# A graph layer followed by masked multi-head attention, each layer-normalised

A Trainium2 kernel in Tile, and a series of changes to it. Each change is traced through the code, then its result is given.

For every batch the kernel forms a graph layer (two weight products, a sum over neighbours, a bias scaled by degree, a layer norm) and then masked attention with an output projection and a second norm. `unshifted_path` walks the batches in groups of two: while group `g` is in attention, the `Layer0` objects `first` and `second` prepare batches `b1` and `b2`, and `b3` and `b3 + 1` are loaded. The tensor engine multiplies operands cut into head, low and diff parts, with weight parts fetched by `bring` into a ring of `factor` slots, and the scalar and vector engines empty the PSUM banks and share the remaining arithmetic with GpSimd. Most instructions pass through `in_order`, which keeps them in the order of the code, while semaphores derived from tile accesses and slot releases order the engines against each other. The totals in `rtot` and `etot` feed a final test against `LIMIT`.

## The inputs

The reference program's inputs, by name, type and shape:

~~~text
x: float32 [64, 256, 512]
adj: int32 [256, 256]
L0_gnn_W: float32 [512, 1024]
L0_gnn_b: float32 [512]
L1_gnn_Wq: float32 [512, 512]
L1_gnn_bq: float32 [512]
L1_gnn_Wk: float32 [512, 512]
L1_gnn_bk: float32 [512]
L1_gnn_Wv: float32 [512, 512]
L1_gnn_bv: float32 [512]
L1_gnn_Wo: float32 [512, 512]
L1_gnn_bo: float32 [512]
~~~

## The kernel

This version passes the check below. Parts that the changes do not touch are left out, as marked.

~~~python
from contextlib import ExitStack
import concourse.bass as bass
import concourse.tile as tile
from concourse import mybir
from concourse.masks import make_identity
from concourse._compat import with_exitstack
F32 = mybir.dt.float32
F32R = mybir.dt.float32r
I32 = mybir.dt.int32
AF = mybir.ActivationFunctionType
ALU = mybir.AluOpType
AX = mybir.AxisListType
PSUM = bass.MemoryType.PSUM
P = 128
EPS = 1e-5
MASK = -3e38
LIMIT = 1e25
def load_weights(nc, pool, w, name):
    t = pool.tile([P, w.shape[0] // P, w.shape[1]], F32, tag=name, name=name)
    nc.scalar.dma_start(out=t, in_=w.rearrange("(c p) o -> p c o", p=P))
    return t
def transposed_graph(nc, a, aT, ident, pool, tag="tr"):
    NT = a.shape[1]
    for jc in range(NT):
        pt = pool.tile([P, 512], F32, tag=tag, name="pt_a")
# ... lines 26 to 28 left out
def layernorm(nc, small, mhalf, t):
    st = small.tile([P, 6], F32, tag="st", name="st")
    nc.vector.bn_stats(st, t)
    mv = small.tile([P, 2], F32, tag="mv", name="mv")
    nc.vector.bn_aggr(mv, st)
    ve = small.tile([P, 1], F32, tag="ve", name="ve")
    nc.vector.tensor_scalar(ve, mv[:, 1:2], EPS, None, ALU.add)
    rstd = small.tile([P, 1], F32, tag="rstd", name="rstd")
    nc.gpsimd.tensor_tensor(rstd, ve, mhalf, ALU.pow)
    nc.vector.tensor_scalar(t, t, mv[:, 0:1], rstd, ALU.subtract, ALU.mult)
def general_path(tc, x, adj, wiT, wjT, b0, wqT, bq, wkT, bk, wvT, bv, woT, bo, out):
    nc = tc.nc
    B, N, D = x.shape
    NT, NC, DH = N // P, D // P, 64
    with ExitStack() as ctx:
        const = ctx.enter_context(tc.tile_pool(name="g_const", bufs=1))
        work = ctx.enter_context(tc.tile_pool(name="g_work", bufs=1))
        small = ctx.enter_context(tc.tile_pool(name="g_small", bufs=2))
        psum = ctx.enter_context(tc.tile_pool(name="g_psum", bufs=2, space=PSUM))
        ident = const.tile([P, P], F32, name="g_ident")
        make_identity(nc, ident)
        mhalf = const.tile([P, 1], F32, name="g_mhalf")
# ... lines 51 to 55 left out
        for n, b in (("b0", b0), ("bv", bv), ("bo", bo)):
            bias[n] = const.tile([P, D], F32, name="g_" + n)
            nc.sync.dma_start(out=bias[n], in_=b.to_broadcast([P, D]))
        for n, b in (("bq", bq), ("bk", bk)):
            bias[n] = const.tile([P, NC], F32, name="g_" + n)
            nc.sync.dma_start(out=bias[n], in_=b)
        adj_i = const.tile([P, NT, N], I32, name="g_adj")
        nc.sync.dma_start(out=adj_i, in_=adj.rearrange("(t p) j -> p t j", p=P))
        a = const.tile([P, NT, N], F32, name="g_a")
        nc.vector.tensor_copy(a, adj_i)
        aT = const.tile([P, NT, N], F32, name="g_aT")
        transposed_graph(nc, a, aT, ident, psum)
        deg = const.tile([P, NT], F32, name="g_deg")
        nc.vector.tensor_reduce(deg, a, AX.X, ALU.add)
        maskb = const.tile([P, NT, N], F32, name="g_maskb")
        nc.vector.tensor_scalar(maskb, a, 0.0, MASK, ALU.is_equal, ALU.mult)
        with tc.For_i(0, B, 1) as i:
            xb = work.tile([P, NT, D], F32, tag="x", name="g_x")
            nc.sync.dma_start(out=xb, in_=x[bass.ds(i, 1)].rearrange("b (t p) d -> p (b t) d", p=P))
            xd = work.tile([P, NT, D], F32, tag="xd", name="g_xd")
            for t in range(NT):
                nc.vector.tensor_scalar(xd[:, t, :], xb[:, t, :], deg[:, t:t + 1], None, ALU.mult)
            def transposed(src, name):
                dst = work.tile([P, NC, N], F32, tag=name, name=name)
                for c in range(NC):
                    pt = psum.tile([P, 512], F32, tag="tr", name="g_pt")
                    for t in range(NT):
                        nc.tensor.transpose(pt[:, t * P:(t + 1) * P], src[:, t, c * P:(c + 1) * P], ident)
                    nc.scalar.copy(dst[:, c, :], pt[:, :N])
                return dst
            xdT = transposed(xd, "g_xdT")
            axT = work.tile([P, NC, N], F32, tag="axT", name="g_axT")
            for c in range(NC):
                pa = psum.tile([P, 512], F32, tag="mm", name="g_pa")
# ... lines 90 to 93 left out
            h = work.tile([P, NT, D], F32, tag="h", name="g_h")
            for t in range(NT):
                ts = slice(t * P, (t + 1) * P)
                po = psum.tile([P, 512], F32, tag="mm", name="g_po")
# ... lines 98 to 106 left out
            qT = work.tile([P, NC, N], F32, tag="qT", name="g_qT")
            kT = work.tile([P, NC, N], F32, tag="kT", name="g_kT")
            for dst, w, b in ((qT, wq_sb, bias["bq"]), (kT, wk_sb, bias["bk"])):
                for oc in range(NC):
                    pq = psum.tile([P, 512], F32, tag="mm", name="g_pq")
# ... lines 112 to 115 left out
            v = work.tile([P, NT, D], F32, tag="v", name="g_v")
            for t in range(NT):
                pv = psum.tile([P, 512], F32, tag="mm", name="g_pv")
# ... lines 119 to 122 left out
            aoT = work.tile([P, NC, N], F32, tag="aoT", name="g_aoT")
            for hd in range(2 * NC):
                pr, j = divmod(hd, 2)
                rows = slice(j * DH, (j + 1) * DH)
                ps = psum.tile([P, NT, N], F32, tag="sc", name="g_ps")
# ... lines 128 to 130 left out
                pe = work.tile([P, NT, N], F32, tag="pe", name="g_pe")
                nc.vector.scalar_tensor_tensor(pe, ps, 0.125, maskb, ALU.mult, ALU.add)
                nmax = small.tile([P, NT], F32, tag="nmax", name="g_nmax")
                nc.vector.tensor_reduce(nmax, pe, AX.X, ALU.max, negate=True)
                nc.vector.tensor_scalar(nmax, nmax, -MASK / 3, None, ALU.min)
                sums = small.tile([P, NT], F32, tag="sums", name="g_sums")
# ... lines 137 to 139 left out
                rs = small.tile([P, NT], F32, tag="rs", name="g_rs")
# ... lines 141 to 143 left out
                pT = work.tile([P, NT, N], F32, tag="pT", name="g_pT")
                for kc in range(NT):
                    pt = psum.tile([P, 512], F32, tag="tr", name="g_pt")
# ... lines 147 to 149 left out
                pav = psum.tile([P, 512], F32, tag="mm", name="g_pav")
# ... lines 151 to 154 left out
            for t in range(NT):
                po = psum.tile([P, 512], F32, tag="mm", name="g_po")
# ... lines 157 to 182 left out
):
    nc = tc.nc
    keep = ctx.enter_context(tc.tile_pool(name="keep", bufs=1))
    flag = keep.tile([P, 1], I32, name="flag")
# ... lines 187 to 191 left out
def unshifted_path(ctx, tc, flag, x, adj, wiT, wjT, b0, wqT, bq, wkT, bk, wvT, bv, woT, bo, out):
    nc = tc.nc
    B, N, D = x.shape
    NT = N // P
    NC = D // P
    DH = 64
    R = 32
    NB = 2
    NG = B // NB
    H = D // 2
    SLOTS = NB * NC // 2
    QSCALE = 0.125
    RING = 7
    UP, DOWN, LIFT = 1 + 2.0 ** -12, 1 - 2.0 ** -13, 2.0 ** 12
    assert NT == 2 and NC == 4
    const = ctx.enter_context(tc.tile_pool(name="const", bufs=1))
    p1 = ctx.enter_context(tc.tile_pool(name="p1", bufs=1))
    p2 = ctx.enter_context(tc.tile_pool(name="p2", bufs=2))
    p3 = ctx.enter_context(tc.tile_pool(name="p3", bufs=3))
    p5 = ctx.enter_context(tc.tile_pool(name="p5", bufs=5))
    stream = ctx.enter_context(tc.tile_pool(name="stream", bufs=RING))
    small = ctx.enter_context(tc.tile_pool(name="small", bufs=3))
    brief = ctx.enter_context(tc.tile_pool(name="brief", bufs=2))
    dram = ctx.enter_context(tc.tile_pool(name="dram", bufs=1, space=bass.MemoryType.DRAM))
    ps_s = ctx.enter_context(tc.tile_pool(name="ps_s", bufs=2, space=PSUM))
    ps_v = ctx.enter_context(tc.tile_pool(name="ps_v", bufs=1, space=PSUM))
    ps_m = ctx.enter_context(tc.tile_pool(name="ps_m", bufs=3, space=PSUM))
    def bank(name):
        return ps_m.tile([P, 512], F32, tag="mm", name=name)
    def score_banks(name):
        return ps_s.tile([P, 2, 512], F32, tag="sc", name=name)
    def score_bank(name):
        return score_banks(name)[:, 0, :]
    def value_bank(name):
        return ps_v.tile([P, 512], F32, tag="av", name=name)
    def in_order(ins):
        tc.keep_in_program_order(ins)
    def anywhere(ins):
        pass
    def matmul(*args, **kw):
        in_order(nc.tensor.matmul(*args, **kw))
    def transpose(*args):
        in_order(nc.tensor.transpose(*args))
    xh = {}
    def load_x(b):
        if b < B:
            xh[b] = p5.tile([P, NT, D], F32, tag="xh", name="xh")
            in_order(nc.sync.dma_start(out=xh[b], in_=x[b].rearrange("(t p) d -> p t d", p=P)))
    b_bc = p1.tile([P, D], F32, tag="spread", name="b_bc")
    xB, hB = {}, {}
    def load_xB(b):
        if b < B:
            xB[b] = p1.tile([P, N // R, P], F32, tag="xB", name="xB")
            for q in range(D // P):
                in_order(nc.sync.dma_start(out=xB[b][q * R:(q + 1) * R],
                                           in_=x[b][:, q * P:(q + 1) * P].rearrange("(r a) n -> r a n", r=R)))
    load_xB(0)
    factors = []
    raw_j = [p1.tile([P, 2, D], F32, tag=t, name="raw") for t in ("xhead", "xlow")]
    raw_i = [p1.tile([P, 2, D], F32, tag=t, name="raw") for t in ("xdiff", f"wj{NC - 1}")]
    adj_i = p2.tile([P, NT, N], I32, tag="pe", name="adj_i")
    for w, raw in ((wjT, raw_j), (wiT, raw_i)):
        for h in range(2):
            in_order(nc.sync.dma_start(out=raw[h], in_=w.rearrange("(p h c) o -> p h c o", h=2, c=2)[:, h]))
    xT, xP, hP, qT, kT, vv, aoT, aoP = ({} for _ in range(8))
    ident = p1.tile([P, P], F32, tag="unused", name="ident")
    make_identity(nc, ident)
    mhalf = const.tile([P, 1], F32, name="mhalf")
    nc.gpsimd.memset(mhalf, -0.5)
    ones = const.tile([P, P], F32, name="ones")
    nc.gpsimd.memset(ones, 1.0)
    rtot = const.tile([P, B, NC // 2], F32, name="rtot")
    etot = const.tile([P, B, NC], F32, name="etot")
    graph = const.tile([P, NT, N], F32R, name="graph")
    maskT = const.tile([P, NT, N], F32, name="maskT")
    degb = const.tile([P, NT, D], F32, name="degb")
    a = p2.tile([P, NT, N], F32, tag="pe", name="a")
    aT = p2.tile([P, NT, N], F32, tag="pk", name="aT")
    deg = const.tile([P, NT], F32, tag="deg", name="deg")
    deg_up = const.tile([P, NT], F32, tag="deg_up", name="deg_up")
# ... lines 272 to 282 left out
    inexact = const.tile([P, 1], F32, name="inexact")
    def check_graph():
        exact = p2.tile([P, NT, N], F32, tag="hF", name="exact")
# ... lines 286 to 288 left out
    def degree_bias():
        for t in range(NT):
            in_order(nc.scalar.activation(degb[:, t, :], b_bc, AF.Identity, scale=deg[:, t:t + 1]))
    def add_bias(b):
        in_order(nc.gpsimd.tensor_tensor(xh[b], xh[b], degb, ALU.add))
    def load_bias(b, name):
        t = const.tile([P, NC], F32, tag=name, name=name)
        in_order(nc.sync.dma_start(out=t, in_=b))
        return t
    def channels(q):
        half, j = divmod(q, 2)
        return slice(j * DH + half * R, j * DH + (half + 1) * R)
# ... lines 301 to 322 left out
    bv_t = const.tile([P, NC], F32, tag="bvt", name="bv_t")
    bo_bc = const.tile([P, D], F32, name="bo_bc")
    weights = {"wq": wqT, "wk": wkT, "wv": wvT, "wo": woT}
    kept = {name: dram.tile([NC, P, 3, D], F32, tag=name, name=name) for name in (*weights, "wi")}
    raws = {"wi": raw_i, "wj": raw_j}
    def load_raw(name, tiles):
        n = NC // len(tiles)
        for i, t in enumerate(tiles):
            if name == "wo":
                load_wo(t, n * i)
            else:
                w = weights[name].rearrange("(p c) o -> p c o", p=P)
                in_order(nc.sync.dma_start(out=t, in_=w[:, n * i:n * (i + 1), :]))
        raws[name] = tiles
    def raw_tile(tag):
        return [p1.tile([P, NC, D], F32, tag=tag, name="raw")]
# ... lines 339 to 343 left out
    def spread_value_bias():
        spread = bias["wide"] = p1.tile([P, NC, P], F32, tag="spread", name="spread")
        in_order(nc.vector.tensor_copy(spread, bv_t.unsqueeze(2).to_broadcast([P, NC, P])))
    bias = {}
    queue = []
    coming = []
    started, lows = [], []
    def bring(several=1, left=1):
        for _ in range(several):
            if queue:
                name, j, first = queue.pop(0)
                f = stream.tile([P, 3, D], F32R, tag="factor", name="factor")
                coming.append(f)
                if first:
                    begin_make(f, name, j)
                    end_makes(left)
                else:
                    end_makes()
                    in_order(nc.scalar.dma_start(out=f.bitcast(F32), in_=kept[name][j]))
    def cut(f):
        return [f[:, i, :].rearrange("p (c o) -> p c o", c=NC) for i in range(3)]
    def begin_make(f, name, j):
        head, lift, diff = cut(f)
        low = lows.pop() if lows else p2.tile([P, NC, P], F32, tag="hF", name="low")
        for cs, raw in pieces(name, j):
            in_order(nc.scalar.activation(head[:, cs], raw, AF.Identity, scale=DOWN))
        for cs, raw in pieces(name, j):
            in_order(nc.gpsimd.tensor_tensor(low[:, cs], raw, head[:, cs].bitcast(F32), ALU.subtract))
        started.append((f, low, name, j))
    def end_makes(left=0):
        while len(started) > left:
            f, low, name, j = started.pop(0)
            head, lift, diff = cut(f)
            in_order(nc.scalar.activation(lift, low, AF.Identity, scale=LIFT))
            in_order(nc.vector.scalar_tensor_tensor(diff, low, LIFT, head.bitcast(F32), ALU.mult, ALU.subtract))
            if name != "wj":
                in_order(nc.sync.dma_start(out=kept[name][j], in_=f.bitcast(F32)))
    def make_first(name, j):
        f = p1.tile([P, 3, D], F32R, tag=f"wj{j if name == 'wj' else j % 2}", name="factor")
        if name == "wj":
            factors.append(f)
        begin_make(f, name, j)
        end_makes(1)
    def fold_value_bias():
        pb = bank("pb")
        for c in range(NC):
            matmul(pb, bias["wide"][:, c], raws["wo"][c][:, 0, :], start=(c == 0), stop=(c == NC - 1))
        in_order(nc.vector.tensor_add(bo_bc, pb, bo_bc))
    def norm_stats(t, order=anywhere):
        st = brief.tile([P, 6], F32, tag="st", name="st")
        order(nc.vector.bn_stats(st, t))
        mv = brief.tile([P, 2], F32, tag="mv", name="mv")
        order(nc.vector.bn_aggr(mv, st))
        ve = brief.tile([P, 1], F32, tag="ve", name="ve")
        order(nc.vector.tensor_scalar(ve, mv[:, 1:2], EPS, None, ALU.add))
        below = small.tile([P, 1], F32, tag="below", name="below")
        order(nc.vector.tensor_scalar(below, mv[:, 0:1], -1.0, None, ALU.mult))
        rstd = small.tile([P, 1], F32, tag="rstd", name="rstd")
        order(nc.gpsimd.tensor_tensor(rstd, ve, mhalf, ALU.pow))
        return below, rstd
    def norm_apply(t, below, rstd, order=anywhere):
        shift = small.tile([P, 1], F32, tag="shift", name="shift")
        order(nc.scalar.activation(shift, below, AF.Identity, scale=rstd))
        order(nc.scalar.activation(t, t, AF.Identity, bias=shift, scale=rstd))
    def norm(t, order=anywhere):
        norm_apply(t, *norm_stats(t, order), order)
    def transposed(dst, blocks):
        in_order(nc.vector.transpose(dst.rearrange("p c (n a) -> p a c n", n=R),
                                     blocks.rearrange("p a (r c) -> p a c r", c=NC)))
    def turn_x(b, tag="xT"):
        if b < B:
            xT[b] = p1.tile([P, NC, N], F32, tag=tag, name="xT")
            transposed(xT[b], xB.pop(b))
    def x_head(b):
        if b < B:
            xP[b] = [p1.tile([P, NC, N], F32R, tag="hA" if b % NB else "xhead", name="x_head"), None, None]
            split_head(xP[b], xT[b])
    def x_diff(b):
        if b < B:
            xP[b][2] = p1.tile([P, NC, N], F32R, tag="hD" if b % NB else "xdiff", name="x_diff")
            split_diff(xP[b], xT[b])
    def x_low(b):
        if b < B:
            xP[b][1] = p1.tile([P, NC, N], F32R, tag="hL" if b % NB else "xlow", name="x_low")
            split_low(xP[b], xT[b], nc.gpsimd)
    def x_least(b):
        if b < B:
            xP[b][2] = p1.tile([P, NC, N], F32R, tag="xdiff", name="x_diff")
            in_order(nc.scalar.activation(xP[b][2], xP[b][0].bitcast(F32), AF.Identity, scale=UP - 1))
    def x_less_low(b):
        if b < B:
            d = xP[b][2]
            in_order(nc.gpsimd.tensor_tensor(d, d.bitcast(F32), xP[b][1].bitcast(F32), ALU.subtract))
    class Layer0:
        def __init__(self, b, plain=False):
            self.b, self.plain, self.streamed = b, plain, None
            self.banks, self.stats, self.mj, self.hi, self.lo = {}, {}, {}, {}, {}
        def times(self, side, t, which=(0, 1, 2), kind="M"):
# ... lines 442 to 444 left out
            X, Y = self.banks[side, t]
# ... lines 446 to 450 left out
            for n in which:
                for c in range(NC):
                    rows_of_product((X, Y), xP[self.b], t, parts[c], c, (n,))
        def graph_half(self, t, which=(0, 1, 2)):
            self.times("j", t, which)
        def take_x(self, t):
            m = self.mj[t] = p3.tile([P, D], F32, tag="mj", name="mj")
            in_order(nc.scalar.activation(m, self.banks["j", t][0], AF.Identity, scale=1.0 if self.plain else UP))
        def take_y(self, t):
            if not self.plain:
                in_order(nc.vector.tensor_add(self.mj[t], self.banks["j", t][1], self.mj[t]))
        def take(self, t):
            self.take_x(t)
            self.take_y(t)
        def cut_up(self, t):
            m = self.mj.pop(t)
            self.hi[t] = p2.tile([P, D], F32R, tag="hi", name="hi")
            self.lo[t] = p3.tile([P, D], F32R, tag="mj", name="lo")
            in_order(nc.scalar.copy(self.hi[t], m))
            in_order(nc.vector.tensor_tensor(self.lo[t], m, self.hi[t].bitcast(F32), ALU.subtract))
        def own_half(self, t, which=(0, 1, 2), kind="M"):
            self.times("i", t, which if len(which) == 1 else (0, 2, 1), kind)
            if len(which) > 1 or which[0] == 2:
                self.add_own(t)
# ... lines 475 to 479 left out
        def neighbours(self):
            self.pa = score_banks("pa")
            for n, (part, j) in enumerate((part, j) for part in (self.hi, self.lo) for j in (1, 0)):
                for i in (1, 0):
                    matmul(self.pa[:, i, :], graph[:, j, i * P:(i + 1) * P], part[j],
                           start=(n == 0), stop=(n == 2 * NT - 1))
        def add(self, t):
            r = xh[self.b][:, t, :]
            in_order(nc.vector.tensor_add(r, self.pa[:, t, :], r))
        def stat(self, t):
            self.stats[t] = norm_stats(xh[self.b][:, t, :], in_order)
        def give(self, t):
            norm_apply(xh[self.b][:, t, :], *self.stats[t], in_order)
    def direct_steps(b):
        k = {}
        stats = {}
        def left(t, h):
            return xT[b][:, 2 * h:2 * h + 2, t * P:(t + 1) * P]
        def graph_half(h):
            if h == 0:
                k["mj"] = score_banks("po")
            for t in (1, 0):
                for c in range(2):
                    matmul(k["mj"][:, t, :], left(t, h)[:, c, :], raw_j[h][:, c, :],
                           start=(h == 0 and c == 0), stop=(h == 1 and c == 1))
        def own_half(t):
            k["mi", t] = bank("po")
            for h in range(2):
                for c in range(2):
                    matmul(k["mi", t], left(t, h)[:, c, :], raw_i[h][:, c, :], start=(h == 0 and c == 0),
                           stop=(h == 1 and c == 1))
        def halves(t):
            if t == 1:
                k["hi"] = {i: p2.tile([P, D], F32R, tag="hi", name="hi") for i in (1, 0)}
                k["lo"] = {i: p3.tile([P, D], F32R, tag="mj", name="lo") for i in (1, 0)}
            in_order(nc.scalar.copy(k["hi"][t], k["mj"][:, t, :]))
            in_order(nc.vector.tensor_tensor(k["lo"][t], k["mj"][:, t, :], k["hi"][t].bitcast(F32), ALU.subtract))
        def add_own(t):
            r = xh[b][:, t, :]
            in_order(nc.vector.scalar_tensor_tensor(r, k["mi", t], deg[:, t:t + 1], r, ALU.mult, ALU.add))
        def neighbours():
            k["pa"] = score_banks("pa")
            for n, (part, j) in enumerate((part, j) for part in ("hi", "lo") for j in (1, 0)):
                for i in (1, 0):
                    matmul(k["pa"][:, i, :], graph[:, j, i * P:(i + 1) * P], k[part][j],
                           start=(n == 0), stop=(n == 2 * NT - 1))
        def add(t):
            r = xh[b][:, t, :]
            in_order(nc.vector.tensor_add(r, k["pa"][:, t, :], r))
        def stat(t):
            stats[t] = norm_stats(xh[b][:, t, :], in_order)
        def give(t):
            norm_apply(xh[b][:, t, :], *stats[t], in_order)
        return graph_half, own_half, halves, add_own, neighbours, add, stat, give
    def three(tags):
        return [p1.tile([P, NC, NB * N], F32R, tag=t, name=t) for t in tags]
    def new_h(g):
        hP[g] = three(("hA", "hL", "hD"))
    def split_head(parts, src):
        in_order(nc.scalar.activation(parts[0], src, AF.Identity, scale=DOWN))
    def split_diff(parts, src):
        in_order(nc.vector.scalar_tensor_tensor(parts[2], parts[0].bitcast(F32), UP, src, ALU.mult, ALU.subtract))
    def split_low(parts, src, engine):
        in_order(engine.tensor_tensor(parts[1], src, parts[0].bitcast(F32), ALU.subtract))
    def split_three(parts, src, engine):
# ... lines 545 to 547 left out
    def cut_parts(parts, cs, cols):
        return [m if m is None else m[:, cs, cols] for m in parts]
    h_cols = {}
    def send_h(b, t):
        i = b % NB
        if t == 1:
            h_cols[b] = dram.tile([NT, D // P, P, P], F32, tag=f"h{i}", name="h_cols")
        in_order(nc.sync.dma_start(out=h_cols[b][t].rearrange("q p n -> p q n"),
                                   in_=xh[b][:, t, :].rearrange("p (q n) -> p q n", n=P)))
    def fetch_h(b, t):
        hB[b, t] = p1.tile([P, P // R, P], F32, tag=f"hB{t}", name="hB")
        in_order(nc.sync.dma_start(out=hB[b, t].rearrange("p a n -> p (a n)"),
                                   in_=h_cols[b][t].rearrange("q (r a) n -> (q r) (a n)", r=R)))
    def turn_h(b, t):
        g, i = divmod(b, NB)
        if i == 0 and t == 1:
            new_h(g)
        hF = p2.tile([P, NC, P], F32, tag="hF", name="hF")
        transposed(hF, hB.pop((b, t)))
        cols = slice(i * N + t * P, i * N + (t + 1) * P)
        return cut_parts(hP[g], slice(0, NC), cols), hF
    def h_transpose(b, t):
        g, i = divmod(b, NB)
        if i == 0 and t == 1:
            new_h(g)
        pt = bank("pt_h").rearrange("p (c n) -> p c n", c=NC)
        for c in range(NC):
            transpose(pt[:, c, :], xh[b][:, t, :].rearrange("p (n c) -> p c n", c=NC)[:, c, :], ident)
        cols = slice(i * N + t * P, i * N + (t + 1) * P)
        split_three(cut_parts(hP[g], slice(0, NC), cols), pt, nc.vector)
    def add_output_bias(b):
        in_order(nc.gpsimd.tensor_tensor(xh[b], xh[b], bo_bc.unsqueeze(1).to_broadcast([P, NT, D]), ALU.add))
    def pair(kind):
        if kind == "S":
            both = score_banks("pxy")
            return both[:, 0, :], both[:, 1, :]
        return bank("px"), value_bank("py") if kind == "A" else bank("py")
    def rows_of_product(banks, parts, t, f, c, which=(0, 1, 2)):
        X, Y = banks
        head, low, diff = (d[:, c, t * P:(t + 1) * P] for d in parts)
        first, end = c == 0, c == NC - 1
        for n in which:
            if n == 0:
                matmul(X, head, f[:, 0, :], start=first, stop=False, skip_group_check=True)
            elif n == 1:
                matmul(Y, diff, f[:, 2, :], start=first, stop=end, skip_group_check=True)
            else:
                matmul(X, low, f[:, 1, :], start=False, stop=end, skip_group_check=True)
    def cols_product(banks, parts, f):
        X, Y = banks
# ... lines 598 to 605 left out
    def qk_step(g, store, tag, bias, m, kind):
        def run():
            if m == 0:
                store[g] = p1.tile([P, NC, NB * N], F32, tag=tag, name=tag)
            X, Y = banks = pair(kind)
            cols_product(banks, hP[g], coming.pop(0))
            dst = store[g][:, m, :]
            in_order(nc.scalar.activation(dst, X, AF.Identity, bias=bias[:, m:m + 1], scale=UP))
            in_order(nc.vector.tensor_add(dst, Y, dst))
            bring()
        return run
    def v_evict(g, i, t, banks):
        X, Y = banks
# ... lines 619 to 621 left out
    def v_step(g, i, t, kind, last):
        def run():
            if g not in vv:
                vv[g] = p1.tile([P, NB, NT, D], F32, tag="v", name="v_sb")
            banks = pair(kind)
            for c in range(NC):
                rows_of_product(banks, hP[g], NT * i + t, coming[0 if last else c], c)
                if last:
                    coming.pop(0)
                    if c == 1:
                        bring(2, 9)
            v_evict(g, i, t, banks)
            if last:
                bring(2)
        return run
    def v_pair(g, i, kinds, last):
        def run():
            if g not in vv:
                vv[g] = p1.tile([P, NB, NT, D], F32, tag="v", name="v_sb")
            banks = {t: pair(kinds[t]) for t in (1, 0)}
            if last:
                for t in (1, 0):
                    for c in range(NC):
                        rows_of_product(banks[t], hP[g], NT * i + t, coming[0 if t == 0 else c], c)
                        if t == 0:
                            coming.pop(0)
                            bring()
                    v_evict(g, i, t, banks[t])
            else:
                for c in range(NC):
                    for t in (1, 0):
                        rows_of_product(banks[t], hP[g], NT * i + t, coming[c], c)
                for t in (1, 0):
                    v_evict(g, i, t, banks[t])
        return run
    def o_steps(g, early, turn):
        banks = {}
        r = {n: xh[NB * g + n // NT][:, n % NT, :] for n in range(NB * NT)}
        def times(n, cs, which):
            for c in cs:
                rows_of_product(banks[n], early if n < NT and c < 2 else aoP[g], n, coming[c], c, which)
        def add_x(n):
            in_order(nc.vector.scalar_tensor_tensor(r[n], banks[n][0], UP, r[n], ALU.mult, ALU.add))
        def add_y(n):
            in_order(nc.vector.tensor_add(r[n], banks[n][1], r[n]))
        def begin():
            banks[0] = pair("M")
            times(0, (0, 1), (0, 1, 2))
        def go_on():
            times(0, (2, 3), (0, 1))
        def own():
            banks[1] = pair("S")
            times(1, (0, 1), (0, 1, 2))
            times(0, (2, 3), (2,))
            times(1, (2, 3), (0, 1))
            times(1, (2, 3), (2,))
        def adds(n):
            add_x(n)
            add_y(n)
        def others():
            banks.update({2: pair("A"), 3: pair("S")})
            for c in range(NC):
                for which in ((0, 1), (2,)):
                    for n in (2, 3):
                        rows_of_product(banks[n], aoP[g], n, coming[0], c, which)
                coming.pop(0)
                if c:
                    bring()
                if c == 1:
                    bring()
                    h1 = turn(1)
                    split_head(*h1)
                    split_low(*h1, nc.gpsimd)
            add_x(2)
            split_diff(*h1)
            add_y(2)
            adds(3)
            split_three(*turn(0), nc.gpsimd)
        return begin, go_on, own, adds, others
    def finish_steps(g):
        rows = [(b, t) for b in (NB * g, NB * g + 1) for t in range(NT)]
        stats = {}
        def take(i):
            for b, t in rows[i:i + NT]:
                stats[b, t] = norm_stats(xh[b][:, t, :], in_order)
        def apply(i):
            for b, t in rows[i:i + NT]:
                norm_apply(xh[b][:, t, :], *stats[b, t], in_order)
            b = rows[i][0]
            in_order(nc.sync.dma_start(out=out[b].rearrange("(t p) d -> p t d", p=P), in_=xh[b]))
        return [lambda: take(0), lambda: apply(0), lambda: take(NT), lambda: apply(NT)]
    def scores(g, w):
        i, pr = divmod(w, NC)
        n0 = i * N
        ps = score_banks("ps").rearrange("p j (t q) -> p j t q", t=NT)
        for kc in range(NT):
            for j in range(2):
                rows = slice(j * DH, (j + 1) * DH)
                matmul(ps[:, j, kc, :], kT[g][rows, pr, n0 + kc * P:n0 + (kc + 1) * P],
                       qT[g][rows, pr, n0:n0 + N], start=True, stop=True)
        def exponentials(pair_up=True):
            pe = p2.tile([P, 2, NT, N], F32, tag="pe", name="pe")
            in_order(nc.vector.tensor_add(
                pe.rearrange("p j t q -> p j (t q)"), ps.rearrange("p j t q -> p j (t q)"),
                maskT.rearrange("p t q -> p (t q)").unsqueeze(1).to_broadcast([P, 2, NT * N])))
            flat = pe.rearrange("p j t q -> p (j t q)")
            in_order(nc.scalar.activation(flat, flat, AF.Exp, scale=QSCALE,
                                          accum_out=etot[:, NB * g + i, pr:pr + 1]))
            made[g, w] = pe, p2.tile([P, 2, N], F32, tag="pk", name="pk")
            if pair_up:
                add_pairs(g, w)
        return exponentials
    def add_pairs(g, w):
        pe, pk = made[g, w]
        in_order(nc.gpsimd.tensor_tensor(pk, pe[:, :, 0, :], pe[:, :, 1, :], ALU.add))
# ... lines 737 to 739 left out
    def target(g, w):
        i, pr = divmod(w, NC)
        return aoT[g][:, pr // 2 * 2:pr // 2 * 2 + 2, i * N:(i + 1) * N]
    def values(g, w):
        i, pr = divmod(w, NC)
        if w == 0:
            aoT[g] = p1.tile([P, NC, NB * N], F32, tag="aoT", name="aoT")
        pp = w % 2
        if pp == 0:
            pavs[g] = value_bank("pav").rearrange("p (r q) -> p r q", r=2)
        pe, _ = made[g, w]
        for kc in range(NT):
            for q in range(P // R):
                d0 = 2 * pr * DH + channels(q).start
                matmul(pavs[g][q * R:(q + 1) * R, pp ^ (q // 2), :], vv[g][:, i, kc, d0:d0 + R], pe[:, q % 2, kc, :],
                       start=(kc == 0), stop=(kc == NT - 1), tile_position=(0, q * R))
    def multiply():
        while products:
            d, spread = products.pop()
            in_order(nc.gpsimd.tensor_tensor(d, d, spread, ALU.mult))
    def divide_two(g, w, apart=False):
        dst = target(g, w)
        last = w == NB * NC - 1 and g < NG - 1
        in_order(nc.scalar.copy(dst, pavs[g]))
        i, pr = divmod(w, NC)
        end = divide(dst, [made.pop((g, w - 1))[1], made.pop((g, w))[1]],
                     rtot[:, NB * g + i, pr // 2:pr // 2 + 1], last, last or g == NG - 1 and w == 3)
        return end if apart else end()
    def total(rden, total_out):
        unused = p1.tile([P, N], F32, tag="unused", name="unused")
        in_order(nc.scalar.activation(unused, rden, AF.Identity, accum_out=total_out))
    def divide_at_once(g, w):
# ... lines 772 to 777 left out
        inverses = p1.tile([P, 2, N], F32, tag="spread", name="rden")
# ... lines 779 to 782 left out
    def end_values(inverses):
        unused = p2.tile([P, 2, N], F32, tag="hi", name="unused")
        in_order(nc.scalar.activation(unused, inverses, AF.Identity, accum_out=rtot[:, B - 1, NC // 2 - 1:NC // 2]))
    def ao_parts(g, i, cs):
        cols = slice(i * N, (i + 1) * N)
        return cut_parts(aoP[g], cs, cols), aoT[g][:, cs, cols]
    def cut_early(g):
        both = p1.tile([P, 2, 2, N], F32R, tag="xlow" if g else "hL", name="early")
        low = p1.tile([P, 2, N], F32R, tag="xdiff" if g else "hD", name="early")
        return [both[:, 0], low, both[:, 1]], aoT[g][:, 0:2, :N]
    def divide(dst, pks, total_out, last, other):
        den = bank("den")[:, :N]
        for pp in range(2):
            for j in range(2):
                q = 2 * pp + j
                matmul(den[q * R:(q + 1) * R, :], ones[:, :R], pks[pp][:, j, :], start=True, stop=True,
                       tile_position=(0, q * R))
        def end():
            spread = (p3 if other else p1).tile([P, 2, N], F32, tag="mj" if other else "spread", name="spread")
            rden = spread[:, 0, :]
            in_order(nc.vector.reciprocal(rden, den))
            for half in range(2):
                issuer = nc.scalar if last and half else nc.sync
                in_order(issuer.dma_start(out=spread[half * DH:(half + 1) * DH, 1, :],
                                          in_=spread[(1 - half) * DH:(2 - half) * DH, 0, :]))
            products.append((dst, spread))
            if last:
                return lambda: total(rden, total_out)
            total(rden, total_out)
        return end
    def run(steps):
        for s in steps:
            s()
    def product_order():
        return [("wv", c) for c in range(NC)] + [(n, m) for m in range(NC) for n in ("wq", "wk")]
# ... lines 818 to 842 left out
    load_raw("wk", [p5.tile([P, NT, D], F32, tag="xh", name="raw") for _ in range(2)])
# ... lines 844 to 847 left out
    spare_lows = p1.tile([P, NC, NC, P], F32, tag="qT", name="lows")
# ... lines 849 to 885 left out
    load_raw("wo", [p.tile([P, 1, D], F32, tag=t, name="raw") for p, t in ((p2, "hi"), (p3, "mj")) for _ in range(2)])
    end_makes()
    add_bias(2)
    v, q_, k = projection_steps(0, "SMSM", False)
    first, second = Layer0(2, True), Layer0(3, True)
    add1(1)
    stat1(1)
# ... lines 893 to 896 left out
    v[1]()
    first.own_half(1, (0,))
    v[0]()
    first.own_half(1, (1,))
    h_transpose(1, 1)
    h_transpose(1, 0)
    first.own_half(1, (2,))
    run(v[3:4])
    bring(3)
    end_makes()
    run(v[2:3])
    for m in range(NC):
        q_[m]()
        if m == 2:
            check_graph()
            spread_value_bias()
        if m < NC - 1:
            k[m]()
    turn_x(3, "wj2")
    load_x(3)
    run([scores(0, 0), scores(0, 1), k[NC - 1]])
    for g in range(NG - 1):
        b1, b2, b3 = NB * (g + 1), NB * (g + 1) + 1, NB * (g + 2)
        every, upper, lower = slice(0, NC), slice(0, 2), slice(2, NC)
        if g == 0:
            fold_value_bias()
            add_bias(b2)
            first.graph_half(1)
            first.take(1)
            first.cut_up(1)
            make_first("wi", 0)
            first.graph_half(0)
            first.take(0)
            first.cut_up(0)
            make_first("wi", 1)
            first.own_half(0)
            end_makes()
        else:
            first.streamed = second.streamed = coming[1:1 + NC]
            k[NC - 1]()
            x_head(b2)
            x_low(b2)
            add_bias(b2)
            first.graph_half(0, (0, 2, 1))
            first.take(0)
            x_diff(b2)
            first.own_half(1, kind="S")
            first.own_half(0, kind="S")
# ... lines 945 to 947 left out
        divide_two(g, 1)
        run([scores(g, 2), scores(g, 3)])
        load_xB(b3)
        second.own_half(1)
        if g == 0:
            make_first("wi", 2)
        second.own_half(0)
        if g:
            for _ in range(NC):
                coming.pop(0)
                bring()
# ... lines 959 to 961 left out
        if g == 0:
            make_first("wi", 3)
            end_makes()
        early = cut_early(g)
        split_head(*early)
        divide_two(g, 3)
        now, later = scores(g, 4), scores(g, 5)
        now()
        second.graph_half(1, (0, 2, 1))
        second.take_x(1)
        later()
        second.take_y(1)
        split_diff(*early)
        split_low(*early, nc.gpsimd)
        first.neighbours()
        second.graph_half(0, (0, 2, 1))
        second.cut_up(1)
        first.add(1)
        first.add(0)
        second.take(0)
        first.stat(1)
        second.cut_up(0)
        first.give(1)
        send_h(b1, 1)
        values(g, 4)
        values(g, 5)
        load_x(b3)
        multiply()
        if g == 0:
            add_output_bias(0)
            add_output_bias(1)
        first.stat(0)
        invert = divide_two(g, 5, True)
        now, later = scores(g, 6), scores(g, 7)
        now()
        fetch_h(b1, 1)
        aoP[g] = three(("qT", "kT"))
        aoP[g].insert(1, None)
        split_head(*ao_parts(g, 0, lower))
        begin, go_on, own, adds, others = o_steps(g, early[0], lambda t: turn_h(b2, t))
        begin()
        later()
        second.neighbours()
        values(g, 6)
        invert()
        values(g, 7)
        split_diff(*ao_parts(g, 0, lower))
        first.give(0)
        send_h(b1, 0)
        second.add(0)
        aoP[g][1], = three(("v",))
        split_low(*ao_parts(g, 0, lower), nc.gpsimd)
        go_on()
        second.add(1)
        multiply()
        total_up = divide_two(g, 7)
        fetch_h(b1, 0)
        split_head(*ao_parts(g, 1, upper))
        second.stat(1)
        split_diff(*ao_parts(g, 1, upper))
        own()
        second.give(1)
        split_low(*ao_parts(g, 1, upper), nc.gpsimd)
        multiply()
        h11 = turn_h(b1, 1)
        adds(0)
        split_head(*ao_parts(g, 1, lower))
        split_head(*h11)
        second.stat(0)
        send_h(b2, 1)
        split_diff(*ao_parts(g, 1, lower))
        split_low(*ao_parts(g, 1, lower), nc.gpsimd)
        adds(1)
        second.give(0)
        h10 = turn_h(b1, 0)
        send_h(b2, 0)
        split_diff(*h11)
        split_low(*h11, nc.vector)
        fetch_h(b2, 1)
        split_head(*h10)
        split_diff(*h10)
        total_up()
        split_low(*h10, nc.vector)
        fetch_h(b2, 0)
        first, second = Layer0(b3) if b3 < B else None, Layer0(b3 + 1)
        v, q_, k = projection_steps(g + 1)
        end = finish_steps(g)
        others()
        turn_x(b3)
        load_xB(b3 + 1)
        if g == 0:
            make_first("wj", 0)
            make_first("wj", 1)
        v[0]()
        if g == 0:
            make_first("wj", 2)
            make_first("wj", 3)
            end_makes()
        x_head(b3)
        x_low(b3)
        v[1]()
        x_diff(b3)
        run([end[0], q_[0], end[1], k[0], end[2], q_[1]])
        if first:
            first.graph_half(1, (0, 2, 1))
            first.take(1)
        run([end[3], k[1]])
        load_x(b3 + 1)
        add_output_bias(b1)
        if g + 2 < NG:
            add_bias(b3)
        run([q_[2]])
        add_output_bias(b2)
        if first:
            first.cut_up(1)
        run([k[2], q_[3]])
        turn_x(b3 + 1)
        run([scores(g + 1, 0), scores(g + 1, 1)])
        if g + 2 == NG:
            k[3]()
    g = NG - 1
    wo_sb = p1.tile([P, NC, D], F32, tag="hA", name="wo_sb")
    load_wo(wo_sb, 0)
# ... lines 1085 to 1091 left out
    def finish(i, t):
        b = NB * g + i
        r = xh[b][:, t, :]
        nc.vector.tensor_add(r, outs[i, t], r)
# ... lines 1096 to 1117 left out
    rhi = const.tile([P, 1], F32, tag="rhi", name="rhi")
    nc.vector.tensor_reduce(rhi, rtot.rearrange("p b c -> p (b c)"), AX.X, ALU.add)
    ehi = const.tile([P, 1], F32, tag="ehi", name="ehi")
    nc.vector.tensor_reduce(ehi, etot.rearrange("p b c -> p (b c)"), AX.X, ALU.add)
    nc.vector.tensor_scalar(rhi, rhi, LIMIT, None, ALU.is_le)
    good = const.tile([P, 1], F32, tag="good", name="good")
# ... lines 1124 to 1128 left out
def kernel(x, adj, L0_gnn_W, L0_gnn_b, L1_gnn_Wq, L1_gnn_bq, L1_gnn_Wk, L1_gnn_bk,
# ... lines 1130 to 1135 left out
    D = x.shape[-1]
    W = np.asarray(L0_gnn_W)
# ... lines 1138 to 1154 left out
    for name, a in ins.items():
        arrays[f"in_{name}_dram"] = a
        args.append(nc.dram_tensor(f"in_{name}_dram", a.shape, mybir.dt.from_np(a.dtype), kind="ExternalInput").ap())
    args.append(nc.dram_tensor("out_dram", x.shape, F32, kind="ExternalOutput").ap())
# ... lines 1159 to 1163 left out
~~~

## The check

Each version is built for the chip and then run in the instruction-level simulator with its race detector on. The run must end, and the outputs must be finite and agree with the reference within bounds. A version can fail by a data race (a PSUM bank conflict among them), a semaphore race, a deadlock, NaN or inf, wrong values, a read of memory that it has not written, or a refusal by the build. The simulator fills memory that was never written with NaN and refuses most reads of bytes that still belong to an earlier tile. Tile gives a tile its slot at its first write; tiles of one tag take their slots in the order in which the code first writes them, while other ready work may be reordered; a deadlock over slots is found when the kernel is built.

## Change 1, to the kernel above

This one passes the check and is taken as given; some later changes start from it.

~~~diff
--- before.py
+++ after.py
@@ -242,9 +242,8 @@
     def load_xB(b):
         if b < B:
             xB[b] = p1.tile([P, N // R, P], F32, tag="xB", name="xB")
-            for q in range(D // P):
-                in_order(nc.sync.dma_start(out=xB[b][q * R:(q + 1) * R],
-                                           in_=x[b][:, q * P:(q + 1) * P].rearrange("(r a) n -> r a n", r=R)))
+            in_order(nc.sync.dma_start(out=xB[b],
+                                       in_=x[b].rearrange("(r a) (q n) -> q r a n", r=R, n=P)))
     load_xB(0)
     factors = []
     raw_j = [p1.tile([P, 2, D], F32, tag=t, name="raw") for t in ("xhead", "xlow")]
~~~

## Change 2, on top of change 1

~~~diff
--- before.py
+++ after.py
@@ -347,7 +347,7 @@
     queue = []
     coming = []
     started, lows = [], []
-    def bring(several=1, left=1):
+    def bring(several=1, left=1, issuer=None):
         for _ in range(several):
             if queue:
                 name, j, first = queue.pop(0)
@@ -358,7 +358,7 @@
                     end_makes(left)
                 else:
                     end_makes()
-                    in_order(nc.scalar.dma_start(out=f.bitcast(F32), in_=kept[name][j]))
+                    in_order((issuer or nc.sync).dma_start(out=f.bitcast(F32), in_=kept[name][j]))
     def cut(f):
         return [f[:, i, :].rearrange("p (c o) -> p c o", c=NC) for i in range(3)]
     def begin_make(f, name, j):
@@ -685,9 +685,9 @@
                         rows_of_product(banks[n], aoP[g], n, coming[0], c, which)
                 coming.pop(0)
                 if c:
-                    bring()
+                    bring(issuer=nc.scalar)
                 if c == 1:
-                    bring()
+                    bring(issuer=nc.scalar)
                     h1 = turn(1)
                     split_head(*h1)
                     split_low(*h1, nc.gpsimd)
@@ -939,22 +939,23 @@
             first.graph_half(0, (0, 2, 1))
             first.take(0)
             x_diff(b2)
+            second.graph_half(1)
+            second.take_x(1)
             first.own_half(1, kind="S")
-            first.own_half(0, kind="S")
+            second.take_y(1)
             first.cut_up(0)
         values(g, 0)
         values(g, 1)
         divide_two(g, 1)
         run([scores(g, 2), scores(g, 3)])
         load_xB(b3)
-        second.own_half(1)
         if g == 0:
+            second.own_half(1)
             make_first("wi", 2)
-        second.own_half(0)
-        if g:
-            for _ in range(NC):
-                coming.pop(0)
-                bring()
+            second.own_half(0)
+        else:
+            first.own_half(0)
+            second.own_half(1)
         values(g, 2)
         values(g, 3)
         multiply()
@@ -966,10 +967,17 @@
         divide_two(g, 3)
         now, later = scores(g, 4), scores(g, 5)
         now()
-        second.graph_half(1, (0, 2, 1))
-        second.take_x(1)
+        if g == 0:
+            second.graph_half(1, (0, 2, 1))
+            second.take_x(1)
+        else:
+            second.own_half(0)
+            for _ in range(NC):
+                coming.pop(0)
+                bring()
         later()
-        second.take_y(1)
+        if g == 0:
+            second.take_y(1)
         split_diff(*early)
         split_low(*early, nc.gpsimd)
         first.neighbours()
~~~

Factor fetches in `bring` default to the sync queue, and for `g > 0` the products of `first` and `second` are reordered, with `second.graph_half(1)` moved earlier. Two things are to be checked: whether every `mj` tile gets one of its three slots without waiting on a later reader, and whether the factors in `second.streamed` stay held until `second.own_half(0)` has read them.

Pool `p3` has three slots for tag `mj`, which `take_x` uses for `mj` and `cut_up` for `lo`. In trip `g` = 1 one slot holds `first.lo[1]`, written by `first.cut_up(1)` late in the trip before. `first.take(0)` fills the second with `first.mj[0]`, and the moved `second.take_x(1)` fills the third with `second.mj[1]`. Next in the tag's order comes the `lo` of `first.cut_up(0)`.

No slot can come free. `first.mj[0]` is read by the very `nc.vector.tensor_tensor` that writes this `lo`. `first.lo[1]` ends with `first.neighbours()`, which stands on the tensor engine behind the products of `first.own_half(0)` and `second.own_half`. `second.mj[1]` ends with `second.cut_up(1)`, whose own `lo` queues behind this one. The vector engine, held in program order, stops at this write, so `nc.vector.reciprocal(rden, den)` never runs and `den` keeps one of three `mm` banks; the products behind run out of banks in turn, and the tensor engine never reaches `first.neighbours()`. The circle is closed.

The factors are safe: the four `coming.pop(0)` and `bring()` follow `second.own_half(0)`. The build still ends in a deadlock on `mj`.

Verdict: it deadlocks.

Result: the version deadlocked.

~~~text
DeadlockException: Deadlock detected!
Tile lo_1636 (needed by I-1638, InstTensorTensor from kernel.py::469) is waiting for a slot of tag 'mj' of pool 'p3' (bufs=3); all of that tag's slots are held by lo_1500, mj_1598, mj_1617.
Tile px_1707 (needed by I-1709, InstMatmult from kernel.py::232) is waiting for a slot of tag 'mm' of pool 'ps_m' (bufs=3); all of that tag's slots are held by den_1658, px_1691, py_1692.
If the tiles on a line above must be live at the same time, raise bufs= for their tag or give some of them another tag.
  line 1166, in kernel: with tile_.TileContext(nc) as tc:
~~~

## Change 3, on top of change 1

~~~diff
--- before.py
+++ after.py
@@ -347,7 +347,7 @@
     queue = []
     coming = []
     started, lows = [], []
-    def bring(several=1, left=1):
+    def bring(several=1, left=1, issuer=None):
         for _ in range(several):
             if queue:
                 name, j, first = queue.pop(0)
@@ -358,7 +358,7 @@
                     end_makes(left)
                 else:
                     end_makes()
-                    in_order(nc.scalar.dma_start(out=f.bitcast(F32), in_=kept[name][j]))
+                    in_order((issuer or nc.sync).dma_start(out=f.bitcast(F32), in_=kept[name][j]))
     def cut(f):
         return [f[:, i, :].rearrange("p (c o) -> p c o", c=NC) for i in range(3)]
     def begin_make(f, name, j):
@@ -685,9 +685,9 @@
                         rows_of_product(banks[n], aoP[g], n, coming[0], c, which)
                 coming.pop(0)
                 if c:
-                    bring()
+                    bring(issuer=nc.scalar)
                 if c == 1:
-                    bring()
+                    bring(issuer=nc.scalar)
                     h1 = turn(1)
                     split_head(*h1)
                     split_low(*h1, nc.gpsimd)
@@ -706,9 +706,11 @@
         def apply(i):
             for b, t in rows[i:i + NT]:
                 norm_apply(xh[b][:, t, :], *stats[b, t], in_order)
+        def store(i):
             b = rows[i][0]
             in_order(nc.sync.dma_start(out=out[b].rearrange("(t p) d -> p t d", p=P), in_=xh[b]))
-        return [lambda: take(0), lambda: apply(0), lambda: take(NT), lambda: apply(NT)]
+        return [lambda: take(0), lambda: apply(0), lambda: take(NT), lambda: apply(NT), lambda: store(0),
+                lambda: store(NT)]
     def scores(g, w):
         i, pr = divmod(w, NC)
         n0 = i * N
@@ -1064,16 +1066,16 @@
         if first:
             first.graph_half(1, (0, 2, 1))
             first.take(1)
-        run([end[3], k[1]])
-        load_x(b3 + 1)
+        run([end[3], k[1], end[4]])
         add_output_bias(b1)
         if g + 2 < NG:
             add_bias(b3)
         run([q_[2]])
+        load_x(b3 + 1)
         add_output_bias(b2)
         if first:
             first.cut_up(1)
-        run([k[2], q_[3]])
+        run([k[2], q_[3], end[5]])
         turn_x(b3 + 1)
         run([scores(g + 1, 0), scores(g + 1, 1)])
         if g + 2 == NG:
~~~

Factor fetches in `bring` default to the sync queue, the stores of `finish_steps` become separate later steps, and `load_x(b3 + 1)` moves after `q_[2]`. Two things are to be checked: whether each `load_x` takes an `xh` slot whose store precedes it on the sync queue, and whether no fetch into `factor` waits there on work queued behind it.

Late in trip `g` the five `xh` slots hold batches `2g`, `2g + 1`, `b1`, `b2` and `b3`. `end[4]` is `store(0)`, which reads batch `2g`; it stands after `k[1]`, and `load_x(b3 + 1)` comes after `q_[2]` and takes that slot. `end[5]` is `store(NT)`, which reads batch `2g + 1`; the next trip's `load_x(b3)` takes that slot. Each store is ahead of its load on the sync queue, and a slot is released only after all its accessors. Between the `apply` and the `store` of a batch nothing else updates its tile. This place holds.

A fetch waits for a released `factor` slot and for `kept[name][j]`. The slot's last readers are matmuls earlier in the code: `qk_step` runs `cols_product` before `bring()`, and the four pops follow `second.own_half(0)`. No `bring` or pop has moved, so seven slots cover the same live factors. `kept` is written by `end_makes` on the sync queue, ahead of the fetch. For its data, a store of `out` ahead of a fetch waits only for earlier scalar activations. Nothing queued behind a fetch is needed by it.

Verdict: it passes the check.

Result: the version passed the check.

## Change 4, on top of change 3

~~~diff
--- before.py
+++ after.py
@@ -242,8 +242,9 @@
     def load_xB(b):
         if b < B:
             xB[b] = p1.tile([P, N // R, P], F32, tag="xB", name="xB")
-            in_order(nc.sync.dma_start(out=xB[b],
-                                       in_=x[b].rearrange("(r a) (q n) -> q r a n", r=R, n=P)))
+            for q in range(D // P):
+                in_order(nc.sync.dma_start(out=xB[b][q * R:(q + 1) * R],
+                                           in_=x[b][:, q * P:(q + 1) * P].rearrange("(r a) n -> r a n", r=R)))
     load_xB(0)
     factors = []
     raw_j = [p1.tile([P, 2, D], F32, tag=t, name="raw") for t in ("xhead", "xlow")]
~~~

The single DMA in `load_xB` is replaced by four, each filling `R` partitions of `xB[b]` from one block of `P` columns of `x[b]`. Two things are to be checked: whether the four slices together fill all of `xB[b]` in the order that `transposed` expects, and whether four DMAs on the sync queue can wait for the `xB` slot without blocking its release.

The four slices cover partitions 0 to 31, 32 to 63, 64 to 95 and 96 to 127, each [32, 8, 128]. Slice `q` takes columns `128q` to `128q + 127`, so partition `32q + r` holds `x[b][8r + a, 128q + n]`. `transposed` reads the last 128 as `(r c)` with `c=NC` and writes nodes as `(n a)` with `n=R`. The Trainium skill's page "VectorE: DVE Perf Modes" says the engine transposes 32 by 32 blocks, so column `4r' + c` lands on partition `32q + r'`, place `c`, node `8r + a`. The channel is `4(32q + r') + c`, the `(p c)` order of the weights. All of the tile is filled as expected.

Tag `xB` has one slot, released by the transpose in `turn_x`. In the loop, `load_xB(b3)`, `turn_x(b3)`, `load_xB(b3 + 1)` and `turn_x(b3 + 1)` alternate. The first of four DMAs waits for a transpose earlier in the code; the other three write the same tile. That transpose needs the `xT` slot, whose readers, for `g` > 0 `x_head`, `x_low` and `x_diff`, are earlier too. No awaited work stands behind the DMAs.

Verdict: it passes the check.

Result: the version passed the check.

## Change 5, on top of change 3

~~~diff
--- before.py
+++ after.py
@@ -1066,7 +1066,8 @@
         if first:
             first.graph_half(1, (0, 2, 1))
             first.take(1)
-        run([end[3], k[1], end[4]])
+        run([end[3], k[1]])
+        load_x(b3 + 1)
         add_output_bias(b1)
         if g + 2 < NG:
             add_bias(b3)
~~~

The step `end[4]` is dropped after `k[1]`, and a call of `load_x(b3 + 1)` is put there, ahead of the existing call after `q_[2]`. Two things are to be checked: whether the five `xh` slots serve every `load_x` without a wait on a store queued behind it, and whether every batch of `out` is written by a store.

At the first `load_x(b3 + 1)` the five `xh` slots belong to batches `2g`, `2g + 1`, `b1`, `b2` and `b3`. The last access to batch `2g` is now the `norm_apply` of `end[1]`, earlier in the code, so this load takes its slot. Batch `2g + 1` keeps its slot until `end[5]`, which stands behind both loads on the sync queue. The second load rebinds `xh[b3 + 1]` before anything reads the first copy, whose only access is its own DMA; that slot is released once the DMA has landed. Neither load waits on `end[5]`, so the slots hold.

`finish_steps` writes `out` in `store` alone. Index 4 is `store(0)`, for batch `NB * g`, and index 5 is `store(NT)`, for batch `NB * g + 1`. The lists now run `end[0]`, `end[1]`, `end[2]`, `end[3]` and `end[5]`. In each trip of the loop batch `2g` is normalised, but no store copies its tile to `out`. Batches 0, 2, up to `B - 4` of `out` stay unwritten, which is NaN in the simulator.

Verdict: it produces NaN or inf.

Result: the version produced NaN or inf.

~~~text
output 0 (64, 256, 512): relative error nan (under 2e-2 is asked for); farthest at (0, 0, 0): nan for -0.18147477507591248; 4063232 of 8388608 elements are not finite
~~~

## Change 6, to the kernel above

~~~diff
--- before.py
+++ after.py
@@ -201,7 +201,7 @@
     H = D // 2
     SLOTS = NB * NC // 2
     QSCALE = 0.125
-    RING = 7
+    RING = 6
     UP, DOWN, LIFT = 1 + 2.0 ** -12, 1 - 2.0 ** -13, 2.0 ** 12
     assert NT == 2 and NC == 4
     const = ctx.enter_context(tc.tile_pool(name="const", bufs=1))
@@ -210,8 +210,7 @@
     p3 = ctx.enter_context(tc.tile_pool(name="p3", bufs=3))
     p5 = ctx.enter_context(tc.tile_pool(name="p5", bufs=5))
     stream = ctx.enter_context(tc.tile_pool(name="stream", bufs=RING))
-    small = ctx.enter_context(tc.tile_pool(name="small", bufs=3))
-    brief = ctx.enter_context(tc.tile_pool(name="brief", bufs=2))
+    small = ctx.enter_context(tc.tile_pool(name="small", bufs=4))
     dram = ctx.enter_context(tc.tile_pool(name="dram", bufs=1, space=bass.MemoryType.DRAM))
     ps_s = ctx.enter_context(tc.tile_pool(name="ps_s", bufs=2, space=PSUM))
     ps_v = ctx.enter_context(tc.tile_pool(name="ps_v", bufs=1, space=PSUM))
@@ -247,7 +246,7 @@
                                            in_=x[b][:, q * P:(q + 1) * P].rearrange("(r a) n -> r a n", r=R)))
     load_xB(0)
     factors = []
-    raw_j = [p1.tile([P, 2, D], F32, tag=t, name="raw") for t in ("xhead", "xlow")]
+    raw_j = [p2.tile([P, 2, D], F32, tag="xhead", name="raw") for _ in range(2)]
     raw_i = [p1.tile([P, 2, D], F32, tag=t, name="raw") for t in ("xdiff", f"wj{NC - 1}")]
     adj_i = p2.tile([P, NT, N], I32, tag="pe", name="adj_i")
     for w, raw in ((wjT, raw_j), (wiT, raw_i)):
@@ -390,11 +389,11 @@
             matmul(pb, bias["wide"][:, c], raws["wo"][c][:, 0, :], start=(c == 0), stop=(c == NC - 1))
         in_order(nc.vector.tensor_add(bo_bc, pb, bo_bc))
     def norm_stats(t, order=anywhere):
-        st = brief.tile([P, 6], F32, tag="st", name="st")
+        st = small.tile([P, 6], F32, tag="st", name="st")
         order(nc.vector.bn_stats(st, t))
-        mv = brief.tile([P, 2], F32, tag="mv", name="mv")
+        mv = small.tile([P, 2], F32, tag="mv", name="mv")
         order(nc.vector.bn_aggr(mv, st))
-        ve = brief.tile([P, 1], F32, tag="ve", name="ve")
+        ve = small.tile([P, 1], F32, tag="ve", name="ve")
         order(nc.vector.tensor_scalar(ve, mv[:, 1:2], EPS, None, ALU.add))
         below = small.tile([P, 1], F32, tag="below", name="below")
         order(nc.vector.tensor_scalar(below, mv[:, 0:1], -1.0, None, ALU.mult))
@@ -416,7 +415,7 @@
             transposed(xT[b], xB.pop(b))
     def x_head(b):
         if b < B:
-            xP[b] = [p1.tile([P, NC, N], F32R, tag="hA" if b % NB else "xhead", name="x_head"), None, None]
+            xP[b] = [p2.tile([P, NC, N], F32R, tag="xhead", name="x_head"), None, None]
             split_head(xP[b], xT[b])
     def x_diff(b):
         if b < B:
@@ -787,8 +786,8 @@
         cols = slice(i * N, (i + 1) * N)
         return cut_parts(aoP[g], cs, cols), aoT[g][:, cs, cols]
     def cut_early(g):
-        both = p1.tile([P, 2, 2, N], F32R, tag="xlow" if g else "hL", name="early")
-        low = p1.tile([P, 2, N], F32R, tag="xdiff" if g else "hD", name="early")
+        both = p1.tile([P, 2, 2, N], F32R, tag="xlow", name="early")
+        low = p1.tile([P, 2, N], F32R, tag="xdiff", name="early")
         return [both[:, 0], low, both[:, 1]], aoT[g][:, 0:2, :N]
     def divide(dst, pks, total_out, last, other):
         den = bank("den")[:, :N]
@@ -902,7 +901,7 @@
     h_transpose(1, 0)
     first.own_half(1, (2,))
     run(v[3:4])
-    bring(3)
+    bring(2)
     end_makes()
     run(v[2:3])
     for m in range(NC):
@@ -918,25 +917,28 @@
     for g in range(NG - 1):
         b1, b2, b3 = NB * (g + 1), NB * (g + 1) + 1, NB * (g + 2)
         every, upper, lower = slice(0, NC), slice(0, 2), slice(2, NC)
+        load_x(b3)
+        load_xB(b3)
         if g == 0:
             fold_value_bias()
+            add_output_bias(0)
+            add_output_bias(1)
             add_bias(b2)
+            for c in range(NC - 1):
+                make_first("wi", c)
             first.graph_half(1)
             first.take(1)
             first.cut_up(1)
-            make_first("wi", 0)
             first.graph_half(0)
             first.take(0)
+            first.own_half(0)
             first.cut_up(0)
-            make_first("wi", 1)
-            first.own_half(0)
+            make_first("wi", NC - 1)
             end_makes()
         else:
             first.streamed = second.streamed = coming[1:1 + NC]
             k[NC - 1]()
-            x_head(b2)
             x_low(b2)
-            add_bias(b2)
             first.graph_half(0, (0, 2, 1))
             first.take(0)
             x_diff(b2)
@@ -947,10 +949,7 @@
         values(g, 1)
         divide_two(g, 1)
         run([scores(g, 2), scores(g, 3)])
-        load_xB(b3)
         second.own_half(1)
-        if g == 0:
-            make_first("wi", 2)
         second.own_half(0)
         if g:
             for _ in range(NC):
@@ -959,9 +958,6 @@
         values(g, 2)
         values(g, 3)
         multiply()
-        if g == 0:
-            make_first("wi", 3)
-            end_makes()
         early = cut_early(g)
         split_head(*early)
         divide_two(g, 3)
@@ -985,30 +981,27 @@
         send_h(b1, 1)
         values(g, 4)
         values(g, 5)
-        load_x(b3)
         multiply()
-        if g == 0:
-            add_output_bias(0)
-            add_output_bias(1)
-        first.stat(0)
         invert = divide_two(g, 5, True)
         now, later = scores(g, 6), scores(g, 7)
         now()
-        fetch_h(b1, 1)
+        later()
         aoP[g] = three(("qT", "kT"))
         aoP[g].insert(1, None)
-        split_head(*ao_parts(g, 0, lower))
         begin, go_on, own, adds, others = o_steps(g, early[0], lambda t: turn_h(b2, t))
         begin()
-        later()
         second.neighbours()
+        split_head(*ao_parts(g, 0, lower))
+        invert()
+        split_diff(*ao_parts(g, 0, lower))
+        first.stat(0)
+        first.give(0)
+        fetch_h(b1, 1)
+        send_h(b1, 0)
+        second.add(1)
+        second.add(0)
         values(g, 6)
-        invert()
         values(g, 7)
-        split_diff(*ao_parts(g, 0, lower))
-        first.give(0)
-        send_h(b1, 0)
-        second.add(0)
         aoP[g][1], = three(("v",))
         split_low(*ao_parts(g, 0, lower), nc.gpsimd)
         go_on()
@@ -1062,6 +1055,7 @@
         v[1]()
         x_diff(b3)
         run([end[0], q_[0], end[1], k[0], end[2], q_[1]])
+        turn_x(b3 + 1)
         if first:
             first.graph_half(1, (0, 2, 1))
             first.take(1)
@@ -1072,10 +1066,12 @@
             add_bias(b3)
         run([q_[2]])
         add_output_bias(b2)
+        x_head(b3 + 1)
         if first:
             first.cut_up(1)
         run([k[2], q_[3]])
-        turn_x(b3 + 1)
+        if g + 2 < NG:
+            add_bias(b3 + 1)
         run([scores(g + 1, 0), scores(g + 1, 1)])
         if g + 2 == NG:
             k[3]()
~~~

`RING` drops to six, `brief` merges into `small`, `xhead` moves to `p2`, `cut_early` uses fixed tags, and loads, biases, weight makes and layer steps are reordered. Two things are to be checked: whether each half of `second.pa` is added to `xh[b2]` exactly once, and whether six `factor` slots suffice for every `bring` to proceed.

`second.neighbours()` fills `second.pa`, and `add(t)` runs `nc.vector.tensor_add(r, self.pa[:, t, :], r)` on `xh[b2][:, t, :]`. The diff puts `second.add(1)` and `second.add(0)` after `send_h(b1, 0)` and takes out the old `second.add(0)`. The old `second.add(1)` after `go_on()` stays. Each trip therefore adds half 0 once and half 1 twice. The second call finds the same sums, because the tile is not released before its last reader. `second.stat(1)` and `second.give(1)` come after both calls, so the norm is taken of rows whose neighbour sum is doubled against the input, the own product and the bias, which no shift and scale undoes. Rows 128 to 255 of batches 3, 5, up to `B - 1` are wrong.

`RING` loses one slot and `bring(3)` becomes `bring(2)`, so `coming` is one entry shorter from there on. Every later `bring` follows enough pops: one for one in `qk_step`, `v_pair`, the pop loop and `others` after `c == 1`, two for two at `c == 1` in `others` and in the last `v_step`. Six slots suffice, and the doubled addition alone decides.

Verdict: it gives wrong values.

Result: the version gave wrong values.

~~~text
output 0 (64, 256, 512): relative error 6.070e-02 (under 2e-2 is asked for); farthest at (19, 159, 144): -0.2595100998878479 for 0.36636883020401
~~~

## Change 7, to the kernel above

~~~diff
--- before.py
+++ after.py
@@ -1071,6 +1071,7 @@
         if g + 2 < NG:
             add_bias(b3)
         run([q_[2]])
+        load_x(b3 + 1)
         add_output_bias(b2)
         if first:
             first.cut_up(1)
~~~

A further call of `load_x(b3 + 1)` is inserted after `q_[2]`, while the earlier call before `add_output_bias(b1)` stays. Two things are to be checked: whether the five `xh` slots can hold the additional tile without a wait that never ends, and whether every later access to `xh[b3 + 1]` uses the tile of the last load, with no update left in the earlier one.

`apply` in this kernel issues the store of `out[b]` itself, so `end[1]` stores batch `2g` and `end[3]` stores batch `2g + 1`. Both stand on the sync queue ahead of the first `load_x(b3 + 1)`. The other three of the five `xh` slots hold `b1`, `b2` and `b3`. The first load takes the slot of `2g` and the inserted one the slot of `2g + 1`, each after a store that is already queued. The first copy has no access but its own DMA, so its slot is released when that lands, and the next trip's `load_x(b3)` takes it. Three loads per trip meet three ended tiles, and no wait is endless. In the last trip `b3 + 1` is `B + 1`, and both calls do nothing under `if b < B`.

Between the two calls stand `add_output_bias(b1)`, `add_bias(b3)` and `q_[2]`, which do not touch `xh[b3 + 1]`. The second call rebinds the entry, and `add_bias(b2)`, `second.add` and `second.stat` of the next trip look it up when they run. Both loads copy the same `x[b]`, so no update is lost.

Verdict: it passes the check.

Result: the version passed the check.
